# A change to a kernel

A Trainium2 kernel in raw Bass. Each change is traced through the code before it is run; then its result is given, and at the end why.

## The inputs

From the reference program:

~~~python
kernel_name = 'mk_gnn_resnorm_d1_gnn_r32_c59dbb'
_drawn_inputs = setup_inputs
def setup_inputs(seed: int=0):
    np.random.seed(seed)
    _w = jnp.asarray
    def _rec_inputs():
        import jax
        import jax.numpy as jnp
        _gk = jax.random.key(seed)
        x = -0.0003713 + 1 * jax.random.normal(jax.random.fold_in(_gk, 1), (3125, 256), jnp.float32)
        src = jax.random.randint(jax.random.fold_in(_gk, 2), (50000,), 0, 3125, jnp.int32)
        dst = jax.random.randint(jax.random.fold_in(_gk, 3), (50000,), 0, 3125, jnp.int32)
        _o = jnp.argsort(dst, stable=True)
        src = src[_o]
        dst = dst[_o]
        edge_type_8 = jax.random.randint(jax.random.fold_in(_gk, 12), (50000,), 0, 8, jnp.int32)
        return (x, src, dst, edge_type_8)
    x, src, dst, edge_type_8 = _rec_inputs()
    def _L0_gnn_setup():
        import jax, jax.numpy as jnp
        import numpy as np
        N, E = (50000, 25000)
        IN = HID = OUT = 256
        K = 3
        def _gcn_norm(edge_index, num_nodes):
            row, col = (edge_index[0], edge_index[1])
            deg = jax.ops.segment_sum(jnp.ones((edge_index.shape[1],), jnp.float32), col, num_segments=num_nodes)
            dis = jnp.where(deg > 0, jax.lax.rsqrt(jnp.maximum(deg, 1.0)), 0.0)
            return dis[row] * dis[col]
        def _tagconv(x, src, dst, norm, W, b):
            out = x @ W[0]
            h = x
            for k in range(1, K + 1):
                msg = norm[:, None] * h[src]
                h = jax.ops.segment_sum(msg, dst, num_segments=x.shape[0])
                out = out + h @ W[k]
            return out + b
        key = jax.random.key(seed)
        ks = jax.random.split(key, 9)
        s = 0.02
        return {'x': jax.random.normal(ks[0], (N, IN), dtype=jnp.float32), 'edge_index': jax.random.randint(ks[1], (2, E), 0, N, dtype=jnp.int32), 'edge_type': jax.random.randint(ks[2], (E,), 0, 8, dtype=jnp.int32), 'W1': jax.random.normal(ks[3], (K + 1, IN, HID), dtype=jnp.float32) * s, 'b1': jnp.zeros((HID,), dtype=jnp.float32), 'W2': jax.random.normal(ks[4], (K + 1, HID, HID), dtype=jnp.float32) * s, 'b2': jnp.zeros((HID,), dtype=jnp.float32), 'W3': jax.random.normal(ks[5], (K + 1, HID, OUT), dtype=jnp.float32) * s, 'b3': jnp.zeros((OUT,), dtype=jnp.float32)}
    _L0_gnn_all = _L0_gnn_setup()
    _L0_gnn_in = {k: v for k, v in _L0_gnn_all.items() if k in ('W1', 'b1', 'W2', 'b2', 'W3', 'b3')}
    del _L0_gnn_all
    return {'x': x, 'src': src, 'dst': dst, 'edge_type_8': edge_type_8, 'L0_gnn_W1': _L0_gnn_in['W1'], 'L0_gnn_b1': _L0_gnn_in['b1'], 'L0_gnn_W2': _L0_gnn_in['W2'], 'L0_gnn_b2': _L0_gnn_in['b2'], 'L0_gnn_W3': _L0_gnn_in['W3'], 'L0_gnn_b3': _L0_gnn_in['b3']}
def setup_inputs(seed=0):
    import zlib
    import numpy as np
    out = dict(_drawn_inputs(seed))
    spreads = {'L0_gnn_b1': (0.0, 0.544), 'L0_gnn_b2': (0.0, 0.1), 'L0_gnn_b3': (0.0, 0.1)}
    factors = {'L0_gnn_W1': 3.608}
    for name, (base, spread) in spreads.items():
        noise = np.random.default_rng([zlib.crc32(name.encode()), seed]).standard_normal(out[name].shape)
        drawn = base * np.exp(spread * noise) if base else spread * noise
        out[name] = jnp.asarray(drawn.astype(out[name].dtype))
    for name, factor in factors.items():
        out[name] = (out[name] * factor).astype(out[name].dtype)
    return out
~~~

## The kernel

This version passes the check below.

~~~python
from contextlib import ExitStack
import concourse.bass as bass
from concourse import mybir
P = 128
N = 3125
E = 50000
F = 256
NT = 25
NP = NT * P
TAIL = N - (NT - 1) * P
GW = 11
NG = 285
BG = 95
NQ = 3
KEYS = NT * GW
WIN = 256
GRAN = 16
NR = 8
SB_ = 6
NB = 4
RB = 4
SC = 2048.0
SV = 16.0
EPS = 1e-5
ALU = mybir.AluOpType
ACT = mybir.ActivationFunctionType
AX = mybir.AxisListType
F32 = mybir.dt.float32
F16 = mybir.dt.float16
F8 = mybir.dt.float8e4
I32 = mybir.dt.int32
I16 = mybir.dt.int16
def rows(t):
    return P if t < NT - 1 else TAIL
def schedule():
    out = [("T", 0, 0), ("T", 0, 1)]
    for t in range(NT):
        if t + 2 < NT:
            out.append(("T", 0, t + 2))
        out.append(("P", 0, 3, t))
    for L in range(3):
        for k in (2, 1, 0):
            for t in range(NT):
                out.append(("P", L, k, t))
                if k == 0 and L < 2:
                    if t >= 1:
                        out.append(("T", L + 1, t - 1))
                    if t >= 2:
                        out.append(("P", L + 1, 3, t - 2))
        if L < 2:
            out.append(("T", L + 1, NT - 1))
            out.append(("P", L + 1, 3, NT - 2))
            out.append(("P", L + 1, 3, NT - 1))
    return out
def bass_tag_gnn_layernorm(nc, x, table, heads, Ws, bs, out):
    SCHED = schedule()
    pe_no, v_no, t_no = {}, {}, {}
    for it in SCHED:
        if it[0] == "T":
            t_no[it[1:]] = len(t_no)
        else:
            pe_no[it[1:]] = len(pe_no)
            if it[2] > 0:
                v_no[it[1:]] = len(v_no)
    vbuf = {(L, k): (L + 3 - k) % 2 for L in range(3) for k in (3, 2, 1)}
    with ExitStack() as ctx:
        def sb(name, shape, dt):
            return ctx.enter_context(nc.sbuf_tensor(name, shape, dt))
        def ps(name, shape, dt):
            return ctx.enter_context(nc.psum_tensor(name, shape, dt))
        def sem(name):
            return ctx.enter_context(nc.semaphore(name))
        A8 = sb("A8", [P, NT, NP], F8)
        V = [sb(f"V{i}", [P, NT, 512], F16) for i in range(2)]
        gT = sb("gT", [P, NT, 2, 2, P], F16)
        Whl = sb("Whl", [P, 3, 2, 4, 512], F16)
        bb = sb("bb", [P, 3, F], F32)
        identf = sb("identf", [P, P], F32)
        iotaB = sb("iotaB", [P, P], F16)
        iotaK = sb("iotaK", [P, KEYS + 1], F16)
        ones16 = sb("ones16", [P, 2], F16)
        thr = sb("thr", [P, 2, NQ], F32)
        cnt = sb("cnt", [P, 4], F32)
        idx = sb("idx", [P, 4], I32)
        dg = sb("dg", [P, 8, NT], F32)
        cst = sb("cst", [P, 5, NT], F32)
        xr = sb("xr", [P, RB, F], F32)
        t1 = sb("t1", [P, RB, F], F32)
        t2 = sb("t2", [P, 2, F], F32)
        w = sb("w", [P, RB, F], F32)
        g = sb("g", [P, RB, F], F32)
        lnb = sb("lnb", [P, RB, 12], F32)
        epst = sb("epst", [P, 2], F32)
        Wraw = V[0][:, :, :].rearrange("p a b -> p (a b)")[:, 0:12288].bitcast(F32).rearrange(
            "p (l c k n) -> p l c k n", l=3, c=2, k=4)
        v1 = V[1][:, :, :].rearrange("p a b -> p (a b)")
        Wsc = v1[:, 0:4096].bitcast(F32).rearrange("p (m n) -> p m n", m=8)
        KB = v1[:, 4096:4096 + 2 * NQ * 4 * BG].bitcast(F32).rearrange("p (q m e) -> p q m e", q=NQ, m=4)
        oh = v1[:, 6400:6400 + NR * 404].rearrange("p (r e) -> p r e", r=NR)
        g1 = gT[:, :, :, :, :].rearrange("p a b c d -> p (a b c d)")
        H = g1[:, 0:6250].bitcast(I32)
        junk = g1[:, 6256:6256 + N]
        G = g1[:, 9472:9472 + 3072].bitcast(I32).rearrange("p (q s e) -> p q s e", q=NQ, s=2)
        tmi = w[:, 0:2, :]
        tmf = t1
        bank = [ps(f"pb{i}", [P, 512], F32) for i in range(8)]
        PB = bank[0:NB]
        TB = bank[NB:NB + 2]
        DG = bank[7]
        names = ("s_h s_w s_b s_cst s_cnt s_idx s_gat s_wk s_ki s_kt s_kb s_oh s_vis s_ev s_deg s_dg s_sq s_cs "
                 "s_whi s_wp s_x s_ps s_a1 s_d1 s_a2 s_v s_gx s_g s_tp s_th s_tl s_z s_ln s_sd s_o s_out s_dd").split()
        S = {n: sem(n) for n in names}
        s_xl = [sem(f"s_xl{i}") for i in range(RB)]
        s_ol = [sem(f"s_ol{i}") for i in range(RB)]
        s_gl = [sem(f"s_gl{i}") for i in range(NQ)]
        block = ctx.enter_context(nc.Block())
        def deg_after(t):
            return min(NG - 1, (P * (t + 1) - 1) // GW)
        @block.sync
        def _(sp):
            def store(t):
                sp.wait_ge(S["s_o"], t + 1)
                sp.dma_start(out[t * P:t * P + rows(t), :], g[0:rows(t), t % RB, :]).then_inc(s_ol[t % RB], 16)
            sp.dma_start(H[0:BG, :], heads.rearrange("(a n) -> a n", a=1).broadcast_to([BG, N])).then_inc(S["s_h"], 16)
            for L in range(3):
                for c in range(2):
                    sp.dma_start(Wraw[:, L, c, :, :], Ws[L][:, c * P:(c + 1) * P, :].rearrange("k f n -> f k n"))\
                      .then_inc(S["s_w"], 16)
            for L in range(3):
                sp.dma_start(bb[:, L, :], bs[L].rearrange("(a n) -> a n", a=1).broadcast_to([P, F])).then_inc(S["s_b"], 16)
            for i in range(2 * NT):
                t = i % NT
                if i >= RB:
                    if i - RB < NT:
                        sp.wait_ge(S["s_gx"], i - RB + 1)
                    else:
                        sp.wait_ge(S["s_z"], i - RB - NT + 1)
                sp.dma_start(xr[0:rows(t), i % RB, :], x[t * P:t * P + rows(t), :]).then_inc(s_xl[i % RB], 16)
                if i - NT - RB >= 0:
                    store(i - NT - RB)
            for t in range(NT - RB, NT):
                store(t)
            for i in range(RB):
                sp.wait_ge(s_ol[i], 16 * len(range(i, NT, RB)))
        @block.gpsimd
        def _(pool):
            pool.memset(identf[:, :], 0.0).then_inc(S["s_cst"], 1)
            pool.iota(thr[:, 0, :], pattern=[[GW * BG, NQ]], base=0, channel_multiplier=GW,
                      allow_small_or_imprecise_dtypes=True).then_inc(S["s_cst"], 1)
            pool.iota(thr[:, 1, :], pattern=[[GW * BG, NQ]], base=5, channel_multiplier=GW,
                      allow_small_or_imprecise_dtypes=True).then_inc(S["s_cst"], 1)
            pool.iota(iotaB[:, :], pattern=[[1, P]], base=0, channel_multiplier=0,
                      allow_small_or_imprecise_dtypes=True).then_inc(S["s_cst"], 1)
            pool.iota(iotaK[:, :], pattern=[[1, KEYS + 1]], base=-5, channel_multiplier=0,
                      allow_small_or_imprecise_dtypes=True).then_inc(S["s_cst"], 1)
            pool.memset(ones16[:, :], 1.0).then_inc(S["s_cst"], 1)
            pool.memset(epst[:, :], EPS).then_inc(S["s_cst"], 1)
            pool.memset(A8[:, :, (NG - 1) * GW:NP], 0.0).then_inc(S["s_cst"], 1)
            pool.wait_ge(S["s_cst"], 1)
            pool.affine_select(out=identf[:, :], in_=identf[:, :], compare_op=ALU.not_equal, fill=1.0, base=0,
                               pattern=[[-1, P]], channel_multiplier=1).then_inc(S["s_cst"], 1)
            for q in range(NQ):
                pool.wait_ge(S["s_idx"], q + 1)
                pool.indirect_dma_start(G[0:BG, q, :, :].rearrange("p s e -> p (s e)"), None, table[:, :],
                                        bass.IndirectOffsetOnAxis(ap=idx[0:BG, q:q + 1], axis=0)).then_inc(s_gl[q], 16)
            for L in range(3):
                raw = Wraw[:, L].rearrange("p c k n -> p (c k) n")
                sc = Wsc
                hl = Whl[:, L].rearrange("p c k n -> p (c k) n")
                if L == 0:
                    pool.wait_ge(S["s_w"], 96)
                else:
                    pool.wait_ge(S["s_wp"], 3 * L)
                pool.tensor_scalar(sc, raw, SV * SC, None, ALU.mult).then_inc(S["s_wp"], 1)
                pool.wait_ge(S["s_whi"], L + 1)
                pool.wait_ge(S["s_wp"], 3 * L + 1)
                pool.tensor_scalar(raw, hl[:, :, 0:F], SC, None, ALU.mult).then_inc(S["s_wp"], 1)
                pool.wait_ge(S["s_wp"], 3 * L + 2)
                pool.tensor_tensor(hl[:, :, F:512], sc, raw, ALU.subtract).then_inc(S["s_wp"], 1)
        @block.scalar
        def _(act):
            act.wait_ge(S["s_w"], 96)
            for L in range(3):
                act.activation(Whl[:, L].rearrange("p c k n -> p (c k) n")[:, :, 0:F],
                               Wraw[:, L].rearrange("p c k n -> p (c k) n"), ACT.Copy, scale=SV).then_inc(S["s_whi"], 1)
            act.wait_ge(S["s_cst"], 8)
            for gi in range(NG):
                n = min(GW, N - gi * GW)
                act.wait_ge(S["s_vis"], gi + 1)
                act.activation(A8[:, :, gi * GW:gi * GW + n],
                               bank[gi % SB_][:, 0:KEYS].rearrange("p (a w) -> p a w", w=GW)[:, :, 0:n],
                               ACT.Copy, saturate=False).then_inc(S["s_ev"], 1)
            act.wait_ge(S["s_dg"], 2)
            act.activation(dg[:, 2, :], dg[:, 1, :], ACT.Sqrt).then_inc(S["s_sq"], 1)
            act.wait_ge(S["s_cs"], 1)
            def g_first(t):
                r = rows(t)
                act.wait_ge(s_xl[t % RB], 16 * (t // RB + 1))
                if t >= RB:
                    act.wait_ge(S["s_tp"], t - RB + 1)
                act.activation(g[:, t % RB, :], xr[:, t % RB, :], ACT.Copy,
                               scale=cst[:, 2, t:t + 1]).then_inc(S["s_gx"], 1)
            g_first(0)
            g_first(1)
            g_first(2)
            for it in SCHED:
                if it[0] == "T":
                    _, L, t = it
                    j = t_no[(L, t)]
                    act.wait_ge(S["s_tp"], j + 1)
                    act.activation(gT[:, t, :, 0, :], TB[j % 2][:, 0:F].rearrange("p (c m) -> p c m", c=2),
                                   ACT.Copy, scale=1.0 / SC).then_inc(S["s_th"], 1)
                    if L == 0 and t + 3 < NT:
                        g_first(t + 3)
                    continue
                _, L, k, t = it
                e = pe_no[(L, k, t)]
                act.wait_ge(S["s_ps"], e + 1)
                if e >= RB:
                    act.wait_ge(S["s_d1"], e - RB + 1)
                lo = PB[e % NB][:, F:512]
                if k > 0:
                    sc = cst[:, 0, t:t + 1]
                elif L < 2:
                    sc = 1.0 / SV
                else:
                    sc = cst[:, 4, t:t + 1]
                act.activation(t1[:, e % RB, :], lo, ACT.Copy, scale=sc).then_inc(S["s_a1"], 1)
                if k > 0:
                    v = v_no[(L, k, t)]
                    act.wait_ge(S["s_d1"], e + 1)
                    act.activation(V[vbuf[(L, k)]][:, t, 0:F], w[:, e % RB, :], ACT.Copy,
                                   scale=1.0 / SC).then_inc(S["s_a2"], 1)
                elif L == 2:
                    act.wait_ge(S["s_ln"], t + 1)
                    act.activation(lnb[:, t % RB, 8:9], lnb[:, t % RB, 7:8], ACT.Sqrt,
                                   bias=epst[:, 0:1]).then_inc(S["s_sd"], 1)
        @block.tensor
        def _(pe):
            pe.wait_ge(S["s_cst"], 9)
            done = 0
            def degree(t):
                pe.wait_ge(S["s_ev"], deg_after(t) + 1)
                for a in range(NT):
                    mm = pe.matmul(DG[:, t:t + 1], A8[:, a, t * P:(t + 1) * P], ones16[:, 0:1],
                                   start=(a == 0), stop=(a == NT - 1))
                mm.then_inc(S["s_deg"], 1)
            for q in range(NQ):
                pe.wait_ge(S["s_ki"], q + 1)
                for m in range(4):
                    src = tmf[0:BG, 2 + m // 2, (m % 2) * P:(m % 2 + 1) * P]
                    mm = pe.transpose(bank[6][:, m * P:m * P + BG], src, identf[0:BG, 0:BG])
                mm.then_inc(S["s_kt"], 1)
                for gl in range(BG):
                    gi = q * BG + gl
                    if gi >= SB_:
                        pe.wait_ge(S["s_ev"], gi - SB_ + 1)
                    for k in range(2):
                        vis = 2 * gi + k
                        pe.wait_ge(S["s_oh"], vis + 1)
                        mm = pe.matmul(bank[gi % SB_][:, 0:KEYS], oh[:, vis % NR, 0:P],
                                       oh[:, vis % NR, P:P + KEYS], start=(k == 0), stop=(k == 1))
                    mm.then_inc(S["s_vis"], 1)
                    if done < NT - 1 and gi >= deg_after(done) + 5:
                        degree(done)
                        done += 1
            while done < NT:
                degree(done)
                done += 1
            pe.wait_ge(S["s_wp"], 9)
            for it in SCHED:
                if it[0] == "T":
                    _, L, t = it
                    j = t_no[(L, t)]
                    if L == 0:
                        pe.wait_ge(S["s_gx"], t + 1)
                    else:
                        pe.wait_ge(S["s_g"], j - NT + 1)
                    if j >= 2:
                        pe.wait_ge(S["s_tl"], j - 1)
                    for c in range(2):
                        mm = pe.transpose(TB[j % 2][:, c * P:(c + 1) * P], g[:, j % RB, c * P:(c + 1) * P],
                                          identf[:, :])
                    mm.then_inc(S["s_tp"], 1)
                    continue
                _, L, k, t = it
                e = pe_no[(L, k, t)]
                if e >= NB:
                    pe.wait_ge(S["s_d1"], e - NB + 1)
                if k == 3:
                    pe.wait_ge(S["s_tl"], t_no[(L, t)] + 1)
                acc = PB[e % NB]
                for c in range(2):
                    pe.matmul(acc[:, :], gT[:, t, c, 0, :], Whl[:, L, c, k, :], start=(c == 0), stop=False,
                              skip_group_check=True)
                    mm = pe.matmul(acc[:, F:512], gT[:, t, c, 1, :], Whl[:, L, c, k, 0:F], start=False,
                                   stop=(k == 3 and c == 1), skip_group_check=True)
                if k < 3:
                    src = V[vbuf[(L, k + 1)]]
                    for a in range(NT):
                        if t == 0:
                            pe.wait_ge(S["s_v"], v_no[(L, k + 1, a)] + 1)
                        mm = pe.matmul(acc[:, :], A8[:, a, t * P:(t + 1) * P], src[:, a, :], start=False,
                                       stop=(a == NT - 1), skip_group_check=True)
                mm.then_inc(S["s_ps"], 1)
        @block.vector
        def _(dve):
            H16 = H.bitcast(I16).rearrange("p (n two) -> p n two", two=2)[:, :, 0]
            dve.wait_ge(S["s_h"], 16)
            dve.wait_ge(S["s_cst"], 3)
            for q in range(NQ):
                dve.tensor_scalar(junk[0:BG, :], H16[0:BG, :], thr[0:BG, 0, q:q + 1], None, ALU.is_lt, ALU.add,
                                  accum_out=cnt[0:BG, q:q + 1]).then_inc(S["s_cnt"], 1)
                dve.wait_ge(S["s_cnt"], q + 1)
                dve.tensor_scalar(idx[0:BG, q:q + 1], cnt[0:BG, q:q + 1], -1.0, 0.0, ALU.add,
                                  ALU.max).then_inc(S["s_idx"], 1)
            kk = 0
            def link(ins):
                nonlocal kk
                kk += 1
                ins.then_inc(S["s_wk"], 1)
                dve.wait_ge(S["s_wk"], kk)
            dve.wait_ge(S["s_cst"], 9)
            for q in range(NQ):
                dve.wait_ge(s_gl[q], 16)
                s_, d_ = G[0:BG, q, 0, :], G[0:BG, q, 1, :]
                ai = w[0:BG, 0, :].bitcast(I32)
                bi = w[0:BG, 1, :].bitcast(I32)
                dl, sq = w[0:BG, 2, :], w[0:BG, 3, :]
                if q:
                    dve.wait_ge(S["s_kt"], q)
                link(dve.tensor_scalar(ai, s_, 7, None, ALU.logical_shift_right))
                link(dve.tensor_scalar(bi, s_, P - 1, None, ALU.bitwise_and))
                link(dve.tensor_copy(t1[0:BG, 3, :], bi))
                link(dve.tensor_scalar(dl, d_, thr[0:BG, 1, q:q + 1], None, ALU.subtract))
                link(dve.tensor_tensor(sq, dl, dl, ALU.mult))
                link(dve.tensor_scalar(t1[0:BG, 0, :], sq, 25.5, 1000.0, ALU.is_gt, ALU.mult))
                link(dve.scalar_tensor_tensor(t1[0:BG, 1, :], ai, float(GW), dl, ALU.mult, ALU.add))
                dve.tensor_tensor(t1[0:BG, 2, :], t1[0:BG, 0, :], t1[0:BG, 1, :], ALU.add).then_inc(S["s_ki"], 1)
                dve.wait_ge(S["s_kt"], q + 1)
                dve.tensor_copy(KB[:, q, :, :], bank[6][:, :].rearrange("p (m e) -> p m e", m=4)[:, :, 0:BG])\
                   .then_inc(S["s_kb"], 1)
                dve.wait_ge(S["s_kb"], q + 1)
                for gl in range(BG):
                    gi = q * BG + gl
                    for k in range(2):
                        vis = 2 * gi + k
                        if vis >= NR:
                            dve.wait_ge(S["s_vis"], (vis - NR) // 2 + 1)
                        dve.tensor_scalar(oh[:, vis % NR, 0:P], iotaB[:, :], KB[:, q, 2 + k, gl:gl + 1], None,
                                          ALU.is_equal)
                        dve.tensor_scalar(oh[:, vis % NR, P:P + KEYS], iotaK[:, 0:KEYS], KB[:, q, k, gl:gl + 1],
                                          None, ALU.is_equal).then_inc(S["s_oh"], 1)
            nd = 0
            def dl_(ins):
                nonlocal nd
                nd += 1
                ins.then_inc(S["s_dd"], 1)
                dve.wait_ge(S["s_dd"], nd)
            dve.wait_ge(S["s_deg"], NT)
            dve.tensor_copy(dg[:, 0, :], DG[:, 0:NT]).then_inc(S["s_dg"], 1)
            dve.wait_ge(S["s_dg"], 1)
            dve.tensor_scalar(dg[:, 1, :], dg[:, 0, :], 1.0, None, ALU.max).then_inc(S["s_dg"], 1)
            dve.wait_ge(S["s_dg"], 2)
            dl_(dve.reciprocal(dg[:, 3, :], dg[:, 1, :]))
            dl_(dve.tensor_scalar(dg[:, 4, :], dg[:, 0, :], 1.0, None, ALU.min))
            dl_(dve.tensor_tensor(cst[:, 0, :], dg[:, 3, :], dg[:, 4, :], ALU.mult))
            dl_(dve.tensor_scalar(cst[:, 1, :], cst[:, 0, :], SC, None, ALU.mult))
            dve.wait_ge(S["s_sq"], 1)
            dl_(dve.reciprocal(dg[:, 5, :], dg[:, 2, :]))
            dl_(dve.tensor_tensor(dg[:, 6, :], dg[:, 5, :], dg[:, 1, :], ALU.mult))
            dl_(dve.tensor_tensor(dg[:, 7, :], dg[:, 6, :], dg[:, 2, :], ALU.add))
            dl_(dve.tensor_scalar(cst[:, 2, :], dg[:, 7, :], 0.5 * SC, None, ALU.mult))
            dl_(dve.reciprocal(dg[:, 5, :], dg[:, 7, :]))
            dl_(dve.tensor_scalar(cst[:, 3, :], dg[:, 5, :], 2.0 / SV, None, ALU.mult))
            dve.tensor_scalar(cst[:, 4, :], dg[:, 5, :], 2.0 / (SV * SC), None, ALU.mult).then_inc(S["s_cs"], 1)
            dve.wait_ge(S["s_cs"], 1)
            dve.wait_ge(S["s_b"], 48)
            ng = 0
            for it in SCHED:
                if it[0] == "T":
                    _, L, t = it
                    j = t_no[(L, t)]
                    dve.wait_ge(S["s_th"], j + 1)
                    dve.scalar_tensor_tensor(gT[:, t, :, 1, :], gT[:, t, :, 0, :], -SC,
                                             TB[j % 2][:, 0:F].rearrange("p (c m) -> p c m", c=2),
                                             ALU.mult, ALU.add).then_inc(S["s_tl"], 1)
                    continue
                _, L, k, t = it
                e = pe_no[(L, k, t)]
                hi = PB[e % NB][:, 0:F]
                we = w[:, e % RB, :]
                if k > 0:
                    dve.wait_ge(S["s_a1"], e + 1)
                    v = v_no[(L, k, t)]
                    vb = V[vbuf[(L, k)]]
                    dve.scalar_tensor_tensor(we, hi, cst[:, 1, t:t + 1], t1[:, e % RB, :], ALU.mult,
                                             ALU.add).then_inc(S["s_d1"], 1)
                    dve.wait_ge(S["s_a2"], v + 1)
                    dve.scalar_tensor_tensor(vb[:, t, F:512], vb[:, t, 0:F], -SC, we, ALU.mult,
                                             ALU.add).then_inc(S["s_v"], 1)
                elif L < 2:
                    j = t_no[(L + 1, t)]
                    dve.wait_ge(S["s_a1"], e + 1)
                    dl_(dve.scalar_tensor_tensor(t2[:, t % 2, :], bb[:, L, :], cst[:, 2, t:t + 1],
                                                 t1[:, e % RB, :], ALU.mult, ALU.add))
                    dve.scalar_tensor_tensor(we, hi, SC / SV, t2[:, t % 2, :], ALU.mult,
                                             ALU.add).then_inc(S["s_d1"], 1)
                    dve.wait_ge(S["s_d1"], e + 1)
                    dve.wait_ge(S["s_tp"], j - RB + 1)
                    dve.tensor_scalar(g[:, j % RB, :], we, 0.0, None, ALU.max).then_inc(S["s_g"], 1)
                else:
                    i = NT + t
                    dve.wait_ge(s_xl[i % RB], 16 * (i // RB + 1))
                    r = rows(t)
                    dve.tensor_tensor(t2[:, t % 2, :], xr[:, i % RB, :], bb[:, 2, :], ALU.add).then_inc(S["s_z"], 1)
                    dve.wait_ge(S["s_a1"], e + 1)
                    dve.scalar_tensor_tensor(we, hi, cst[:, 3, t:t + 1], t1[:, e % RB, :], ALU.mult,
                                             ALU.add).then_inc(S["s_d1"], 1)
                    dve.wait_ge(S["s_d1"], e + 1)
                    dve.wait_ge(S["s_z"], t + 1)
                    dl_(dve.tensor_tensor(we, we, t2[:, t % 2, :], ALU.add))
                    ln = lnb[:, t % RB, :]
                    dl_(dve.bn_stats(ln[:, 0:6], we))
                    dve.bn_aggr(ln[:, 6:8], ln[:, 0:6]).then_inc(S["s_ln"], 1)
                    dve.wait_ge(S["s_sd"], t + 1)
                    dl_(dve.reciprocal(ln[:, 9:10], ln[:, 8:9]))
                    if t >= RB:
                        dve.wait_ge(s_ol[t % RB], 16 * (t // RB))
                    dve.tensor_scalar(g[:, t % RB, :], we, ln[:, 6:7], ln[:, 9:10], ALU.subtract,
                                      ALU.mult).then_inc(S["s_o"], 1)
def kernel(**inputs):
    import numpy as _np
    import concourse.bacc as _bacc
    from concourse import mybir as _mybir
    from concourse.bass_utils import run_bass_kernel_spmd as _run
    nc = _bacc.Bacc("TRN2", target_bir_lowering=False, num_devices=1)
    src = _np.asarray(inputs["src"])
    dst = _np.asarray(inputs["dst"])
    pad = _np.full(WIN, -1, _np.int32)
    srcp = _np.concatenate([src, pad])
    dstp = _np.concatenate([dst, pad])
    at = _np.arange(0, E, GRAN)[:, None] + _np.arange(WIN)[None, :]
    arrays = {"x": _np.ascontiguousarray(inputs["x"]),
              "table": _np.ascontiguousarray(_np.concatenate([srcp[at], dstp[at]], axis=1)),
              "heads": _np.ascontiguousarray(dst[::GRAN])}
    for i in (1, 2, 3):
        arrays[f"W{i}"] = _np.ascontiguousarray(inputs[f"L0_gnn_W{i}"])
        arrays[f"b{i}"] = _np.ascontiguousarray(inputs[f"L0_gnn_b{i}"])
    ap = {k: nc.dram_tensor("in_" + k, v.shape, _mybir.dt.from_np(v.dtype), kind="ExternalInput").ap()
          for k, v in arrays.items()}
    out = nc.dram_tensor("out_0", (N, F), _mybir.dt.float32, kind="ExternalOutput").ap()
    bass_tag_gnn_layernorm(nc, ap["x"], ap["table"], ap["heads"], [ap["W1"], ap["W2"], ap["W3"]],
                           [ap["b1"], ap["b2"], ap["b3"]], out)
    r = _run(nc, [{"in_" + k: v for k, v in arrays.items()}], core_ids=[0])
    return r.results[0]["out_0"]
~~~

## The check

Each version is built for the chip and then run in the instruction-level simulator with its race detector on. The run must end, and the outputs must be finite and agree with the reference within bounds. A version can fail by a data race, a semaphore race, a deadlock, NaN or inf, wrong values, a read of memory that it has not written, or a refusal by the build. The simulator fills memory that was never written with NaN and refuses most reads of bytes that still belong to an earlier tile. The race detector takes semaphore waits and drains, with what follows from them, as order. Queue order serves between TensorE's matmuls and transposes, except in the row-tile case below; on another engine it does not order a compute instruction's write after an earlier compute instruction's read, whatever the distance. It also counts as data races, when nothing orders them, two engines on one PSUM bank and 32-partition quadrant, reads included; two matmuls from different row tiles of one tiling mode into one bank and quadrant; and two Pool instructions in which different Q7 cores both read or both write the same 16 partitions, the cores being counted from each operand's start partition. A wait on an engine's compute instruction covers its earlier compute instructions. Most reads of SBUF or PSUM bytes last written under another tensor's name are refused, padding included.

## Change 1, to the kernel above

~~~diff
--- before.py
+++ after.py
@@ -22,6 +22,12 @@
 SC = 2048.0
 SV = 16.0
 EPS = 1e-5
+NCH = -(-E // P)
+PT = 9
+LOW = 2.0 ** -10
+HIGH = 60000.0
+AMAX = 87.5
+NAM = 125
 ALU = mybir.AluOpType
 ACT = mybir.ActivationFunctionType
 AX = mybir.AxisListType
@@ -30,6 +36,7 @@
 F8 = mybir.dt.float8e4
 I32 = mybir.dt.int32
 I16 = mybir.dt.int16
+U8 = mybir.dt.uint8
 def rows(t):
     return P if t < NT - 1 else TAIL
 def schedule():
@@ -52,7 +59,175 @@
             out.append(("P", L + 1, 3, NT - 2))
             out.append(("P", L + 1, 3, NT - 1))
     return out
-def bass_tag_gnn_layernorm(nc, x, table, heads, Ws, bs, out):
+def general_path(nc, x, edges, Ws, bb, vd, out, A8, bank, cst, dg, w, g, lnb, identf, onesf, S, s_msg):
+    line = []
+    region = A8[:, :, :].rearrange("p a b -> p (a b)")
+    at = [0]
+    def take(n, dt=F32):
+        v = region[:, at[0]:at[0] + 4 * n].bitcast(dt)
+        at[0] += 4 * n
+        return v
+    gTs = take(2 * NP).rearrange("p (c n) -> p c n", c=2)
+    Wf = take(2048).rearrange("p (c k n) -> p c k n", c=2, k=4)
+    iot = take(PT * P)
+    oh = take(PT * P)
+    msg = take(F)
+    srcI = take(NCH, I32)
+    dstI = take(NCH, I32)
+    dstF = take(NCH)
+    tmI = take(NCH, I32)
+    dhi = take(NCH)
+    dlo = take(NCH)
+    sm = take(16)
+    smi = take(4, I32)
+    def op(name, fn, inc=1):
+        line.append((name, fn, inc))
+    def loop(fns, lp):
+        line.append(("loop", fns, lp))
+    op("sp", lambda e: e.sem_inc(S["s_turn"], 1), 0)
+    op("sp", lambda e: e.dma_start(srcI, edges[0, :, :]), 16)
+    op("sp", lambda e: e.dma_start(dstI, edges[1, :, :]), 16)
+    op("pool", lambda e: e.iota(iot, pattern=[[1, PT * P]], base=0, channel_multiplier=0,
+                                allow_small_or_imprecise_dtypes=True))
+    op("dve", lambda e: e.tensor_copy(dstF, dstI))
+    op("dve", lambda e: e.tensor_scalar(tmI, dstI, 7, None, ALU.logical_shift_right))
+    op("dve", lambda e: e.tensor_copy(dhi, tmI))
+    op("dve", lambda e: e.tensor_scalar(tmI, dstI, P - 1, None, ALU.bitwise_and))
+    op("dve", lambda e: e.tensor_copy(dlo, tmI))
+    op("dve", lambda e: e.memset(oh, 0.0))
+    DG = bank[7]
+    op("pe", lambda e: e.matmul(DG[:, 0:NT], oh[:, 0:P], oh[:, 0:NT], start=True, stop=False, skip_group_check=True))
+    loops = [0]
+    def deg_dve(e, i, n0):
+        e.wait_ge(S["s_ld"], i + n0)
+        e.tensor_scalar(oh[:, 0:P], iot[:, 0:P], dlo[:, bass.ds(i, 1)], None, ALU.is_equal)
+        e.tensor_scalar(oh[:, P:P + NT], iot[:, 0:NT], dhi[:, bass.ds(i, 1)], None,
+                        ALU.is_equal).then_inc(S["s_lp"], 1)
+    def deg_pe(e, i, n0):
+        e.wait_ge(S["s_lp"], i + n0 + 1)
+        e.matmul(DG[:, 0:NT], oh[:, 0:P], oh[:, P:P + NT], start=False, stop=False,
+                 skip_group_check=True).then_inc(S["s_ld"], 1)
+    loop({"dve": deg_dve, "pe": deg_pe}, 0)
+    op("dve", lambda e: e.tensor_copy(dg[:, 0, :], DG[:, 0:NT]))
+    op("dve", lambda e: e.tensor_scalar(dg[:, 1, :], dg[:, 0, :], 1.0, None, ALU.max))
+    op("act", lambda e: e.activation(dg[:, 2, :], dg[:, 1, :], ACT.Sqrt))
+    op("dve", lambda e: e.reciprocal(dg[:, 3, :], dg[:, 1, :]))
+    op("dve", lambda e: e.tensor_scalar(dg[:, 4, :], dg[:, 0, :], 1.0, None, ALU.min))
+    op("dve", lambda e: e.tensor_tensor(cst[:, 0, :], dg[:, 3, :], dg[:, 4, :], ALU.mult))
+    op("dve", lambda e: e.reciprocal(dg[:, 5, :], dg[:, 2, :]))
+    op("dve", lambda e: e.tensor_tensor(dg[:, 6, :], dg[:, 5, :], dg[:, 1, :], ALU.mult))
+    op("dve", lambda e: e.tensor_tensor(dg[:, 7, :], dg[:, 6, :], dg[:, 2, :], ALU.add))
+    op("dve", lambda e: e.tensor_scalar(cst[:, 2, :], dg[:, 7, :], 0.5, None, ALU.mult))
+    op("dve", lambda e: e.reciprocal(cst[:, 3, :], cst[:, 2, :]))
+    wt, wu = w[:, 0, :], w[:, 1, :]
+    gt, xt = g[:, 0, :], g[:, 1, :]
+    def turned(t):
+        for c in range(2):
+            op("pe", lambda e, c=c: e.transpose(bank[6][:, c * P:(c + 1) * P], gt[:, c * P:(c + 1) * P],
+                                                identf[:, :]))
+        op("dve", lambda e: e.tensor_copy(gTs[:, :, t * P:(t + 1) * P],
+                                          bank[6][:, 0:F].rearrange("p (c m) -> p c m", c=2)))
+    def project(L, k, t, acc, first):
+        for c in range(2):
+            op("pe", lambda e, c=c: e.matmul(acc, gTs[:, c, t * P:(t + 1) * P], Wf[:, c, k, :],
+                                             start=(first and c == 0), stop=False, skip_group_check=True))
+    def v_out(t, acc, b):
+        op("dve", lambda e: e.tensor_scalar(wt, acc, cst[:, 0, t:t + 1], None, ALU.mult))
+        op("sp", lambda e: e.dma_start(vd[b][t * P:(t + 1) * P, :], wt), 16)
+    op("dve", lambda e: e.memset(xt, 0.0))
+    for t in range(NT):
+        op("sp", lambda e, t=t: e.dma_start(xt[0:rows(t), :], x[t * P:t * P + rows(t), :]), 16)
+        op("dve", lambda e, t=t: e.tensor_scalar(gt, xt, cst[:, 2, t:t + 1], None, ALU.mult))
+        turned(t)
+    for L in range(3):
+        for c in range(2):
+            op("sp", lambda e, L=L, c=c: e.dma_start(
+                Wf[:, c, :, :], Ws[L][:, c * P:(c + 1) * P, :].rearrange("k f n -> f k n")), 16)
+        for t in range(NT):
+            acc = bank[0][:, 0:F]
+            project(L, 3, t, acc, True)
+            v_out(t, acc, 1)
+        for k in (2, 1, 0):
+            for q in range(NQ):
+                tiles = list(range(q * PT, min(NT, (q + 1) * PT)))
+                accs = {t: bank[(t - q * PT) // 2][:, F * ((t - q * PT) % 2):F * ((t - q * PT) % 2) + F]
+                        for t in tiles}
+                for t in tiles:
+                    project(L, k, t, accs[t], (t - q * PT) % 2 == 0)
+                loops[0] += 1
+                def hop_dve(e, i, n0, q=q):
+                    e.wait_ge(S["s_ld"], i + n0)
+                    e.tensor_copy(smi[:, 0:1], srcI[:, bass.ds(i, 1)])
+                    e.tensor_scalar(sm[:, 0:1], dstF[:, bass.ds(i, 1)], float(-q * PT * P), None,
+                                    ALU.add).then_inc(S["s_lp"], 1)
+                    e.wait_ge(S["s_lp"], 2 * i + n0 + n0 - NCH + 1)
+                    e.tensor_scalar(oh, iot, sm[:, 0:1], None, ALU.is_equal).then_inc(S["s_lp"], 1)
+                def hop_pool(e, i, n0, ms=s_msg[loops[0] - 1], src=vd[(k + 1) % 2 if k < 2 else 1]):
+                    e.wait_ge(S["s_lp"], 2 * i + n0 + n0 - NCH + 1)
+                    e.sem_inc(S["s_pl"], 1)
+                    e.indirect_dma_start(msg, None, src[:, :],
+                                         bass.IndirectOffsetOnAxis(ap=smi[:, 0:1], axis=0)).then_inc(ms, 16)
+                def hop_pe(e, i, n0, ms=s_msg[loops[0] - 1], tiles=tiles, accs=accs):
+                    e.wait_ge(S["s_lp"], 2 * i + n0 + n0 - NCH + 2)
+                    e.wait_ge(ms, i * 16 + 16)
+                    for n, t in enumerate(tiles):
+                        mm = e.matmul(accs[t], oh[:, n * P:(n + 1) * P], msg, start=False, stop=False,
+                                      skip_group_check=True)
+                    mm.then_inc(S["s_ld"], 1)
+                loop({"dve": hop_dve, "pool": hop_pool, "pe": hop_pe}, loops[0])
+                for t in tiles:
+                    acc = accs[t]
+                    if k > 0:
+                        v_out(t, acc, k % 2)
+                        continue
+                    if L < 2:
+                        op("dve", lambda e, L=L, t=t: e.tensor_scalar(wt, bb[:, L, :], cst[:, 2, t:t + 1], None,
+                                                                      ALU.mult))
+                        op("dve", lambda e, acc=acc: e.tensor_tensor(wu, acc, wt, ALU.add))
+                        op("dve", lambda e: e.tensor_scalar(gt, wu, 0.0, None, ALU.max))
+                        turned(t)
+                        continue
+                    op("sp", lambda e, t=t: e.dma_start(xt[0:rows(t), :], x[t * P:t * P + rows(t), :]), 16)
+                    op("dve", lambda e, t=t, acc=acc: e.scalar_tensor_tensor(wt, acc, cst[:, 3, t:t + 1],
+                                                                             bb[:, 2, :], ALU.mult, ALU.add))
+                    op("dve", lambda e: e.tensor_tensor(wu, wt, xt, ALU.add))
+                    ln = lnb[:, 0, :]
+                    op("dve", lambda e: e.bn_stats(ln[:, 0:6], wu))
+                    op("dve", lambda e: e.bn_aggr(ln[:, 6:8], ln[:, 0:6]))
+                    op("dve", lambda e: e.tensor_scalar(ln[:, 7:8], ln[:, 7:8], EPS, None, ALU.add))
+                    op("act", lambda e: e.activation(ln[:, 8:9], ln[:, 7:8], ACT.Sqrt))
+                    op("dve", lambda e: e.reciprocal(ln[:, 9:10], ln[:, 8:9]))
+                    op("dve", lambda e: e.scalar_tensor_tensor(ln[:, 10:11], ln[:, 9:10], ln[:, 7:8], ln[:, 8:9],
+                                                               ALU.mult, ALU.add))
+                    op("dve", lambda e: e.reciprocal(ln[:, 11:12], ln[:, 10:11]))
+                    op("dve", lambda e: e.tensor_scalar(ln[:, 9:10], ln[:, 11:12], 2.0, None, ALU.mult))
+                    op("dve", lambda e: e.tensor_scalar(gt, wu, ln[:, 6:7], ln[:, 9:10], ALU.subtract, ALU.mult))
+                    op("sp", lambda e, t=t: e.dma_start(out[t * P:t * P + rows(t), :], gt[0:rows(t), :]), 16)
+    def run(eng, name):
+        turn = 0
+        for n, (who, fn, inc) in enumerate(line):
+            if n == 0:
+                if name == who:
+                    fn(eng)
+                turn = 1
+                continue
+            if who == "loop":
+                if name in fn:
+                    eng.wait_ge(S["s_turn"], turn)
+                    with eng.Fori(0, NCH) as i:
+                        fn[name](eng, i, inc * NCH)
+                    if name == "pe":
+                        eng.wait_ge(S["s_ld"], (inc + 1) * NCH)
+                        eng.sem_inc(S["s_turn"], 1)
+                turn += 1
+                continue
+            if who == name:
+                eng.wait_ge(S["s_turn"], turn)
+                fn(eng).then_inc(S["s_turn"], inc)
+            turn += inc
+        eng.wait_ge(S["s_turn"], turn)
+    return run
+def bass_tag_gnn_layernorm(nc, x, table, heads, edges, Ws, bs, vd, out):
     SCHED = schedule()
     pe_no, v_no, t_no = {}, {}, {}
     for it in SCHED:
@@ -91,6 +266,12 @@
         g = sb("g", [P, RB, F], F32)
         lnb = sb("lnb", [P, RB, 12], F32)
         epst = sb("epst", [P, 2], F32)
+        stat = sb("stat", [P, 12 * NT + 3], F32)
+        ast = sb("ast", [P, NAM], F32)
+        chk = sb("chk", [P, 40], F32)
+        want = sb("want", [1, 4], F32)
+        flag = sb("flag", [1, 2], I32)
+        onesf = sb("onesf", [P, 2], F32)
         Wraw = V[0][:, :, :].rearrange("p a b -> p (a b)")[:, 0:12288].bitcast(F32).rearrange(
             "p (l c k n) -> p l c k n", l=3, c=2, k=4)
         v1 = V[1][:, :, :].rearrange("p a b -> p (a b)")
@@ -108,12 +289,19 @@
         TB = bank[NB:NB + 2]
         DG = bank[7]
         names = ("s_h s_w s_b s_cst s_cnt s_idx s_gat s_wk s_ki s_kt s_kb s_oh s_vis s_ev s_deg s_dg s_sq s_cs "
-                 "s_whi s_wp s_x s_ps s_a1 s_d1 s_a2 s_v s_gx s_g s_tp s_th s_tl s_z s_ln s_sd s_o s_out s_dd").split()
+                 "s_whi s_wp s_x s_ps s_a1 s_d1 s_a2 s_v s_gx s_g s_tp s_th s_tl s_z s_ln s_sd s_o s_dd s_st s_ck s_pk s_flag s_turn s_lp s_ld s_pl").split()
         S = {n: sem(n) for n in names}
         s_xl = [sem(f"s_xl{i}") for i in range(RB)]
         s_ol = [sem(f"s_ol{i}") for i in range(RB)]
+        s_msg = [sem(f"s_msg{i}") for i in range(9 * NQ)]
         s_gl = [sem(f"s_gl{i}") for i in range(NQ)]
         block = ctx.enter_context(nc.Block())
+        general = general_path(nc, x, edges, Ws, bb, vd, out, A8, bank, cst, dg, w, g, lnb, identf, onesf, S, s_msg)
+        def ending(eng, name):
+            eng.wait_ge(S["s_flag"], 1)
+            bad = eng.value_load(flag[0:1, 0:1], min_val=0, max_val=1)
+            with eng.If(bad != 0):
+                general(eng, name)
         def deg_after(t):
             return min(NG - 1, (P * (t + 1) - 1) // GW)
         @block.sync
@@ -142,6 +330,7 @@
                 store(t)
             for i in range(RB):
                 sp.wait_ge(s_ol[i], 16 * len(range(i, NT, RB)))
+            ending(sp, "sp")
         @block.gpsimd
         def _(pool):
             pool.memset(identf[:, :], 0.0).then_inc(S["s_cst"], 1)
@@ -155,6 +344,10 @@
                       allow_small_or_imprecise_dtypes=True).then_inc(S["s_cst"], 1)
             pool.memset(ones16[:, :], 1.0).then_inc(S["s_cst"], 1)
             pool.memset(epst[:, :], EPS).then_inc(S["s_cst"], 1)
+            pool.memset(want[:, 0:1], float(E)).then_inc(S["s_cst"], 1)
+            pool.memset(want[:, 1:2], 0.0).then_inc(S["s_cst"], 1)
+            pool.memset(want[:, 2:3], 15.0).then_inc(S["s_cst"], 1)
+            pool.memset(onesf[:, :], 1.0).then_inc(S["s_cst"], 1)
             pool.memset(A8[:, :, (NG - 1) * GW:NP], 0.0).then_inc(S["s_cst"], 1)
             pool.wait_ge(S["s_cst"], 1)
             pool.affine_select(out=identf[:, :], in_=identf[:, :], compare_op=ALU.not_equal, fill=1.0, base=0,
@@ -177,13 +370,14 @@
                 pool.tensor_scalar(raw, hl[:, :, 0:F], SC, None, ALU.mult).then_inc(S["s_wp"], 1)
                 pool.wait_ge(S["s_wp"], 3 * L + 2)
                 pool.tensor_tensor(hl[:, :, F:512], sc, raw, ALU.subtract).then_inc(S["s_wp"], 1)
+            ending(pool, "pool")
         @block.scalar
         def _(act):
             act.wait_ge(S["s_w"], 96)
             for L in range(3):
                 act.activation(Whl[:, L].rearrange("p c k n -> p (c k) n")[:, :, 0:F],
                                Wraw[:, L].rearrange("p c k n -> p (c k) n"), ACT.Copy, scale=SV).then_inc(S["s_whi"], 1)
-            act.wait_ge(S["s_cst"], 8)
+            act.wait_ge(S["s_cst"], 12)
             for gi in range(NG):
                 n = min(GW, N - gi * GW)
                 act.wait_ge(S["s_vis"], gi + 1)
@@ -233,11 +427,11 @@
                                    scale=1.0 / SC).then_inc(S["s_a2"], 1)
                 elif L == 2:
                     act.wait_ge(S["s_ln"], t + 1)
-                    act.activation(lnb[:, t % RB, 8:9], lnb[:, t % RB, 7:8], ACT.Sqrt,
-                                   bias=epst[:, 0:1]).then_inc(S["s_sd"], 1)
+                    act.activation(lnb[:, t % RB, 8:9], lnb[:, t % RB, 7:8], ACT.Sqrt).then_inc(S["s_sd"], 1)
+            ending(act, "act")
         @block.tensor
         def _(pe):
-            pe.wait_ge(S["s_cst"], 9)
+            pe.wait_ge(S["s_cst"], 13)
             done = 0
             def degree(t):
                 pe.wait_ge(S["s_ev"], deg_after(t) + 1)
@@ -303,6 +497,15 @@
                         mm = pe.matmul(acc[:, :], A8[:, a, t * P:(t + 1) * P], src[:, a, :], start=False,
                                        stop=(a == NT - 1), skip_group_check=True)
                 mm.then_inc(S["s_ps"], 1)
+                if (L, k, t) == (2, 0, 13):
+                    pe.wait_ge(S["s_ck"], 1)
+                    pe.transpose(bank[7][0:15, 0:P], chk[:, 0:15], identf[:, :]).then_inc(S["s_pk"], 1)
+                if (L, k, t) == (2, 0, 18):
+                    pe.wait_ge(S["s_ck"], 2)
+                    pe.matmul(bank[7][0:1, 128:130], onesf[:, 0:1], chk[:, 15:17], start=True, stop=True)
+                    pe.matmul(bank[7][0:1, 130:131], onesf[0:15, 0:1], chk[0:15, 21:22], start=True,
+                              stop=True).then_inc(S["s_pk"], 1)
+            ending(pe, "pe")
         @block.vector
         def _(dve):
             H16 = H.bitcast(I16).rearrange("p (n two) -> p n two", two=2)[:, :, 0]
@@ -320,7 +523,7 @@
                 kk += 1
                 ins.then_inc(S["s_wk"], 1)
                 dve.wait_ge(S["s_wk"], kk)
-            dve.wait_ge(S["s_cst"], 9)
+            dve.wait_ge(S["s_cst"], 13)
             for q in range(NQ):
                 dve.wait_ge(s_gl[q], 16)
                 s_, d_ = G[0:BG, q, 0, :], G[0:BG, q, 1, :]
@@ -376,7 +579,39 @@
             dve.tensor_scalar(cst[:, 4, :], dg[:, 5, :], 2.0 / (SV * SC), None, ALU.mult).then_inc(S["s_cs"], 1)
             dve.wait_ge(S["s_cs"], 1)
             dve.wait_ge(S["s_b"], 48)
-            ng = 0
+            nst = nam = 0
+            dve.wait_ge(S["s_whi"], 3)
+            for L in range(3):
+                dve.tensor_reduce(stat[:, 12 * NT + L:12 * NT + L + 1],
+                                  Whl[:, L].rearrange("p c k n -> p (c k) n")[:, :, 0:F], AX.XY, ALU.max,
+                                  apply_absolute_value=True).then_inc(S["s_st"], 1)
+                nst += 1
+            def verdict(part):
+                if part == 0:
+                    verdict_maxima()
+                elif part == 1:
+                    verdict_ranges()
+                else:
+                    dve.wait_ge(S["s_pk"], 2)
+                    dl_(dve.tensor_copy(chk[0:1, 24:27], bank[7][0:1, 128:131]))
+                    dl_(dve.tensor_tensor(chk[0:1, 28:31], chk[0:1, 24:27], want[:, 0:3], ALU.not_equal))
+                    dve.tensor_reduce(flag[:, 0:1], chk[0:1, 28:31], AX.X, ALU.max).then_inc(S["s_flag"], 1)
+            def verdict_maxima():
+                assert nam == NAM
+                dve.wait_ge(S["s_st"], nst)
+                dl_(dve.tensor_reduce(chk[:, 0:12], stat[:, 0:12 * NT].rearrange("p (m t) -> p m t", t=NT), AX.X,
+                                      ALU.max))
+                dl_(dve.tensor_copy(chk[:, 12:15], stat[:, 12 * NT:12 * NT + 3]))
+                dl_(dve.tensor_reduce(chk[:, 15:16], dg[:, 0, :], AX.X, ALU.add))
+                dl_(dve.tensor_reduce(chk[:, 17:18], ast[:, :], AX.X, ALU.max))
+                dve.tensor_scalar(chk[:, 16:17], chk[:, 17:18], AMAX, None, ALU.is_ge).then_inc(S["s_ck"], 1)
+            def verdict_ranges():
+                dve.wait_ge(S["s_pk"], 1)
+                dl_(dve.tensor_reduce(chk[0:15, 18:19], bank[7][0:15, 0:P], AX.X, ALU.max))
+                dl_(dve.tensor_scalar(chk[0:15, 19:20], chk[0:15, 18:19], LOW, None, ALU.is_ge))
+                dl_(dve.tensor_scalar(chk[0:15, 20:21], chk[0:15, 18:19], HIGH, None, ALU.is_le))
+                dve.tensor_tensor(chk[0:15, 21:22], chk[0:15, 19:20], chk[0:15, 20:21],
+                                  ALU.mult).then_inc(S["s_ck"], 1)
             for it in SCHED:
                 if it[0] == "T":
                     _, L, t = it
@@ -385,6 +620,9 @@
                     dve.scalar_tensor_tensor(gT[:, t, :, 1, :], gT[:, t, :, 0, :], -SC,
                                              TB[j % 2][:, 0:F].rearrange("p (c m) -> p c m", c=2),
                                              ALU.mult, ALU.add).then_inc(S["s_tl"], 1)
+                    dve.tensor_reduce(stat[:, 9 * NT + j:9 * NT + j + 1], gT[:, t, :, 0, :], AX.XY, ALU.max,
+                                      apply_absolute_value=True).then_inc(S["s_st"], 1)
+                    nst += 1
                     continue
                 _, L, k, t = it
                 e = pe_no[(L, k, t)]
@@ -399,6 +637,15 @@
                     dve.wait_ge(S["s_a2"], v + 1)
                     dve.scalar_tensor_tensor(vb[:, t, F:512], vb[:, t, 0:F], -SC, we, ALU.mult,
                                              ALU.add).then_inc(S["s_v"], 1)
+                    dve.tensor_reduce(stat[:, v:v + 1], vb[:, t, 0:F], AX.X, ALU.max,
+                                      apply_absolute_value=True).then_inc(S["s_st"], 1)
+                    nst += 1
+                    if k < 3 and nam < NAM:
+                        a_, i_ = nam // 5, nam % 5
+                        dve.tensor_reduce(ast[:, nam:nam + 1], A8[:, a_, 640 * i_:640 * i_ + 640].bitcast(U8), AX.X,
+                                          ALU.max).then_inc(S["s_st"], 1)
+                        nam += 1
+                        nst += 1
                 elif L < 2:
                     j = t_no[(L + 1, t)]
                     dve.wait_ge(S["s_a1"], e + 1)
@@ -411,6 +658,8 @@
                     dve.tensor_scalar(g[:, j % RB, :], we, 0.0, None, ALU.max).then_inc(S["s_g"], 1)
                 else:
                     i = NT + t
+                    if t in (10, 15, 20):
+                        verdict((t - 10) // 5)
                     dve.wait_ge(s_xl[i % RB], 16 * (i // RB + 1))
                     r = rows(t)
                     dve.tensor_tensor(t2[:, t % 2, :], xr[:, i % RB, :], bb[:, 2, :], ALU.add).then_inc(S["s_z"], 1)
@@ -422,13 +671,18 @@
                     dl_(dve.tensor_tensor(we, we, t2[:, t % 2, :], ALU.add))
                     ln = lnb[:, t % RB, :]
                     dl_(dve.bn_stats(ln[:, 0:6], we))
-                    dve.bn_aggr(ln[:, 6:8], ln[:, 0:6]).then_inc(S["s_ln"], 1)
+                    dl_(dve.bn_aggr(ln[:, 6:8], ln[:, 0:6]))
+                    dve.tensor_scalar(ln[:, 7:8], ln[:, 7:8], EPS, None, ALU.add).then_inc(S["s_ln"], 1)
                     dve.wait_ge(S["s_sd"], t + 1)
                     dl_(dve.reciprocal(ln[:, 9:10], ln[:, 8:9]))
+                    dl_(dve.scalar_tensor_tensor(ln[:, 10:11], ln[:, 9:10], ln[:, 7:8], ln[:, 8:9], ALU.mult, ALU.add))
+                    dl_(dve.reciprocal(ln[:, 11:12], ln[:, 10:11]))
+                    dl_(dve.tensor_scalar(ln[:, 9:10], ln[:, 11:12], 2.0, None, ALU.mult))
                     if t >= RB:
                         dve.wait_ge(s_ol[t % RB], 16 * (t // RB))
                     dve.tensor_scalar(g[:, t % RB, :], we, ln[:, 6:7], ln[:, 9:10], ALU.subtract,
                                       ALU.mult).then_inc(S["s_o"], 1)
+            ending(dve, "dve")
 def kernel(**inputs):
     import numpy as _np
     import concourse.bacc as _bacc
@@ -443,6 +697,8 @@
     at = _np.arange(0, E, GRAN)[:, None] + _np.arange(WIN)[None, :]
     arrays = {"x": _np.ascontiguousarray(inputs["x"]),
               "table": _np.ascontiguousarray(_np.concatenate([srcp[at], dstp[at]], axis=1)),
+              "edges": _np.ascontiguousarray(_np.stack([_np.concatenate([src, _np.zeros(NCH * P - E, _np.int32)]),
+                                                        dstp[:NCH * P]]).reshape(2, P, NCH)),
               "heads": _np.ascontiguousarray(dst[::GRAN])}
     for i in (1, 2, 3):
         arrays[f"W{i}"] = _np.ascontiguousarray(inputs[f"L0_gnn_W{i}"])
@@ -450,7 +706,8 @@
     ap = {k: nc.dram_tensor("in_" + k, v.shape, _mybir.dt.from_np(v.dtype), kind="ExternalInput").ap()
           for k, v in arrays.items()}
     out = nc.dram_tensor("out_0", (N, F), _mybir.dt.float32, kind="ExternalOutput").ap()
-    bass_tag_gnn_layernorm(nc, ap["x"], ap["table"], ap["heads"], [ap["W1"], ap["W2"], ap["W3"]],
-                           [ap["b1"], ap["b2"], ap["b3"]], out)
+    vd = [nc.dram_tensor(f"vd{i}", (NP, F), _mybir.dt.float32, kind="Internal").ap() for i in range(2)]
+    bass_tag_gnn_layernorm(nc, ap["x"], ap["table"], ap["heads"], ap["edges"], [ap["W1"], ap["W2"], ap["W3"]],
+                           [ap["b1"], ap["b2"], ap["b3"]], vd, out)
     r = _run(nc, [{"in_" + k: v for k, v in arrays.items()}], core_ids=[0])
     return r.results[0]["out_0"]
~~~

### Trace

1. Hunks in order.
   - Constants NCH=391, PT=9, LOW, HIGH, AMAX=87.5, NAM=125 and U8.
   - `general_path`: a slow fallback. It carves its buffers from A8 and uses banks 0-4, 6 and 7, the `vd` DRAM buffers, and s_turn/s_lp/s_ld/s_pl/s_msg.
   - SBUF tensors stat, ast, chk, want, flag, onesf.
   - Semaphores, plus `ending` (a wait on s_flag, then a branch) on five engines.
   - Four Pool memsets: s_cst thresholds 8→12 and 9→13.
   - ACT Sqrt loses its epst bias.
   - PE: a transpose after (2,0,13), and two matmuls after (2,0,18), into bank 7.
   - DVE: reductions into stat and ast, three verdict stages, and a refined reciprocal square root in lnb.
   - Host: edges and vd.

2. s_cst. Pool increments for identf memset, two thr iotas, iotaB, iotaK, ones16, epst (7), then want ×3 and onesf (11), A8 memset (12), affine_select (13). ACT waits 12, which covers the A8 memset before it writes column 3124. PE and DVE wait 13. DVE's early wait for 3 still means identf and both thr, since the new memsets come later. The counts agree.

3. Space. The old total per partition: A8 80000, V 51200, gT 25600, Whl 24576, bb 3072, five 4096/2048 work buffers 18432, the rest about 2900, near 205760. New: 1212+500+160+16+8+8 = 1904, so near 207664 of about 208 KiB. The roughly 5 KiB left holds. The semaphores are 44 named + 4 + 4 + 27 + 3 = 82, under the 256 on the core, of which some are reserved.

4. stat coverage. Are all 300 maxima columns written before they are read? `stat[:, v:v + 1]` covers v = 0..224 (3 layers × 3 hops × 25). `9 * NT + j` covers 225..299 for j = 0..74. The three weight columns are 300..302. ast counts k = 1, 2 items: 150 are available and 125 taken, the last being (2,2) done and all of L=2, k=1 spare, so `assert nam == NAM` holds. nst = 3 + 225 + 75 + 125 = 428, and all are issued before (2,0,10). `dve.wait_ge(S["s_st"], nst)` can be met and orders the writes. Each group of 25 v's is contiguous by (L,k), since k=0 items take no v number.

5. Could the new reads race with later writers? V: DVE's reduce of `vb[:, t, 0:F]` follows the wait on s_a2. ACT rewrites that tile two hops later after `act.wait_ge(S["s_d1"], e + 1)`, an increment later on DVE, which covers the reduce. gT: the reduce follows s_th. ACT's next write of gT[:, t] waits s_tp of layer L+1, which PE gives only after s_g, a later DVE increment. A8: it is last written under s_ev, and DVE passed `s_deg` at NT, which PE raised after those; nothing writes A8 later on the fast path. Whl: DVE waits s_whi 3, and Pool later writes only columns F:512.

6. Bank 7. DVE's copy of DG ended with s_dg, long before. The transpose of chk[:, 0:15] (K=128, output 15×128) waits s_ck 1; DVE reads it after s_pk 1; the next matmuls wait s_ck 2, which is raised by a DVE instruction after that read; DVE reads 128:131 after s_pk 2. No two engines overlap there. The last matmul has K=15 and the one before it K=128. Is this a row-tile pair? Both start at row 0 and the modes differ, so the clause on different row tiles of one mode does not fit. Both use start=True on disjoint columns; the Trainium skill's PSUM page says that clears bits and not data, so columns 128:130 survive.

7. Deadlock. PE's wait at t=13 needs verdict(0), issued on DVE before t=10's work. PE reaches t=13 needing s_d1 only through t=9. verdict(1) at t=15 needs s_pk 1, given after PE t=13. PE at t=18 needs s_d1 through t=14 and s_ck 2, given before DVE's t=15 work. verdict(2) at t=20 needs PE t=18, which has only earlier needs. No cycle. The s_flag waits come after all engines' fast work, and DVE raises s_flag at t=20.

8. Same-engine hazards in lnb. bn_aggr is now linked through dl_; the in-place add on column 7 is followed by s_ln, then ACT, then s_sd. Columns 9, 10, 11 and the second write of 9 are each separated by dl_ waits. On reuse four tiles later, earlier DVE waits cover the old reads. Values: with s≈√v, (v/s + s) ≈ 2√v, and 2 over that is 1/√v. The epsilon moved before the root as `EPS` added, so the result is unchanged. Sqrt without a bias already occurs on dg.

9. Does the flag stay 0? Degrees sum to 50000 in exact integers below 2^24. AMAX: fp8e4 15 is byte 87 and 16 is 88; random edges give counts of a few. Weight maxima: 16·0.02·3.608·~5 ≈ 5 for W1 and about 1.6 for the others. gT is about x·√deg, tens at most. V starts near 5 and shrinks by about 4 each hop, well above 2^-10. Fifteen range bits sum to 15.0. Tail rows of tile 24 hold finite stale x, as xr was filled by earlier tiles. So `bad` is 0 and the fallback is not taken.

10. Operands. uint8, fp16 and fp32 reduces on DVE; chk and want both start in partition 0; flag is int32 from 0.0. Pool memsets touch SBUF only. The PSUM inputs on DVE are single.

11. The fallback still has to build. Its regions total 13374 words, 53496 B of A8's 80000. s_lp reaches 391 + 27·782 = 21505. Hop sources are vd[1], vd[0], vd[1], against writes vd[1], vd[0], vd[1]: consistent. How the builder treats register-valued waits, `value_load` on PE and loops inside `If` is not settled by the printed lines.

12. Weighing. No fault appears on the executed path. The riskiest new accesses are the bank 7 exchanges, closed by `pe.wait_ge(S["s_ck"], 2)` and `dve.wait_ge(S["s_pk"], 2)`. The remaining risk lies in building the fallback. The forecast is a pass.

Verdict before the run: it passes the check (chance of passing: 77 in 100).

### Result

The version passed the check.

## Why change 1 passed

A near version deadlocked:

~~~text
DeadlockException: Deadlock detected!
simulate(): machine quiescent with 46 timeline(s) still parked — deadlock:
  core 0 I-13145: parked on SemWait { wait: SyncWait { sync_type: semaphore, id: 123, ant_name: Some("s_d1"), wait_mode: sem_ge_imm, wait_value: Some(288), wait_reg: None }, receive_overhead_ns: 29 }
  core 0 I-13162: 
~~~

From that version to this one (the hunks that bear on the fault; 5 others are left out):

~~~diff
--- before.py
+++ after.py
@@ -496,8 +498,8 @@
                                        stop=(a == NT - 1), skip_group_check=True)
                 mm.then_inc(S["s_ps"], 1)
-                if (L, k, t) == (2, 0, 14):
+                if (L, k, t) == (2, 0, 13):
                     pe.wait_ge(S["s_ck"], 1)
                     pe.transpose(bank[7][0:15, 0:P], chk[:, 0:15], identf[:, :]).then_inc(S["s_pk"], 1)
-                if (L, k, t) == (2, 0, 16):
+                if (L, k, t) == (2, 0, 18):
                     pe.wait_ge(S["s_ck"], 2)
                     pe.matmul(bank[7][0:1, 128:130], onesf[:, 0:1], chk[:, 15:17], start=True, stop=True)
@@ -585,5 +587,15 @@
                                   apply_absolute_value=True).then_inc(S["s_st"], 1)
                 nst += 1
-            def verdict():
+            def verdict(part):
+                if part == 0:
+                    verdict_maxima()
+                elif part == 1:
+                    verdict_ranges()
+                else:
+                    dve.wait_ge(S["s_pk"], 2)
+                    dl_(dve.tensor_copy(chk[0:1, 24:27], bank[7][0:1, 128:131]))
+                    dl_(dve.tensor_tensor(chk[0:1, 28:31], chk[0:1, 24:27], want[:, 0:3], ALU.not_equal))
+                    dve.tensor_reduce(flag[:, 0:1], chk[0:1, 28:31], AX.X, ALU.max).then_inc(S["s_flag"], 1)
+            def verdict_maxima():
                 assert nam == NAM
                 dve.wait_ge(S["s_st"], nst)
@@ -594,4 +606,5 @@
                 dl_(dve.tensor_reduce(chk[:, 17:18], ast[:, :], AX.X, ALU.max))
                 dve.tensor_scalar(chk[:, 16:17], chk[:, 17:18], AMAX, None, ALU.is_ge).then_inc(S["s_ck"], 1)
+            def verdict_ranges():
                 dve.wait_ge(S["s_pk"], 1)
                 dl_(dve.tensor_reduce(chk[0:15, 18:19], bank[7][0:15, 0:P], AX.X, ALU.max))
@@ -600,8 +613,4 @@
                 dve.tensor_tensor(chk[0:15, 21:22], chk[0:15, 19:20], chk[0:15, 20:21],
                                   ALU.mult).then_inc(S["s_ck"], 1)
-                dve.wait_ge(S["s_pk"], 2)
-                dl_(dve.tensor_copy(chk[0:1, 24:27], bank[7][0:1, 128:131]))
-                dl_(dve.tensor_tensor(chk[0:1, 28:31], chk[0:1, 24:27], want[:, 0:3], ALU.not_equal))
-                dve.tensor_reduce(flag[:, 0:1], chk[0:1, 28:31], AX.X, ALU.max).then_inc(S["s_flag"], 1)
             for it in SCHED:
                 if it[0] == "T":
@@ -650,6 +659,6 @@
                 else:
                     i = NT + t
-                    if t == 12:
-                        verdict()
+                    if t in (10, 15, 20):
+                        verdict((t - 10) // 5)
                     dve.wait_ge(s_xl[i % RB], 16 * (i // RB + 1))
                     r = rows(t)
~~~

The change could most easily have broken in the handshake between Vector and TensorE inside the last layer's loop.

In the near version Vector ran the whole `verdict()` at `t == 12`, before that tile's own `s_d1` increment. Inside it, `dve.wait_ge(S["s_pk"], 2)` needed matmuls that TensorE issues only after item (2,0,16). The 25 items of (2,0,t) are numbers 275 to 299, so t=16 is e=291. There `pe.wait_ge(S["s_d1"], e - NB + 1)` asks for 288, the increment of (2,0,12), which stands behind the verdict. That is the parked `s_d1` wait with `wait_value: Some(288)`, so I-13145 is likely that TensorE wait. What the other parked instructions wait for is not shown.

Now `if t in (10, 15, 20)` splits the verdict.
- TensorE at t=13 needs `s_d1` through t=9, and `s_ck` 1 is issued before t=10's work.
- `verdict(1)` at t=15 needs only that transpose.
- TensorE at t=18 needs 290, raised by t=14, and then `s_ck` 2 from t=15.
- `verdict(2)` at t=20 finds its matmuls needing nothing later than t=15.

The deciding rule comes from the code: a stage may wait only for TensorE items at most `NB - 1` = 3 tiles ahead of the last finished tile plus one.

On a chip. No chip run of this version is shown, and a pass in the simulator leaves that open.

The trace in hindsight. The forecast was right. Step 7 decided it, with correct limits: t=13 needs t=9, and t=18 needs t=14.

Step 9 is false where it says "V starts near 5 and shrinks by about 4 each hop". Every k adds a fresh projection `gT` times `Whl[:, L, c, k, :]` before the `A8` sum, so only the carried part shrinks and V stays at the order of the projection, far above `LOW`. Its "≈ 5" for W1 recounts to 16·0.02·3.608·5 = 5.8, inside the bounds either way.

Step 6's "the modes differ" is not shown by the printed lines, but its conclusion does not need it: both matmuls read operands that start at partition 0, so they cannot be two different row tiles of one mode. Step 11's doubt about building the fallback is settled, since the kernel built. The fallback's results remain not run by the expected inputs.

To carry over. When a side computation that bounces between two engines is inserted into a loop with rotating buffers, compute for each wait which iteration the other engine must reach, and check that reaching it needs no buffer release standing behind that wait.
